# A change to a kernel

A Trainium2 kernel in raw Bass for eight cores. Each change is traced through the code before it is run; then its result is given, and at the end why.

## The inputs

From the reference program:

~~~python
kernel_name = 'mk_prb_d1_jaxref_2048_4ddb0f'
~~~

The reference program's inputs, by name, type and shape, before any split over the cores:

~~~text
L0_attn_x: float32 [4, 4096, 2048]
L0_attn_Wq: float32 [2048, 2048]
L0_attn_Wk: float32 [2048, 2048]
L0_attn_Wv: float32 [2048, 2048]
L0_attn_Wgk1: float32 [2048, 16]
L0_attn_Wgk2: float32 [16, 2048]
L0_attn_bgk2: float32 [2048]
L0_attn_Wg: float32 [2048, 2048]
L0_attn_gnorm_w: float32 [128]
L0_attn_Wo: float32 [2048, 2048]
L0_ffn_Wr: float32 [2048, 8]
L0_ffn_Wg: float32 [8, 2048, 1408]
L0_ffn_Wu: float32 [8, 2048, 1408]
L0_ffn_Wd: float32 [8, 1408, 2048]
L0_ffn_Sg: float32 [2048, 5632]
L0_ffn_Su: float32 [2048, 5632]
L0_ffn_Sd: float32 [5632, 2048]
L0_ffn_Wsg: float32 [2048, 1]
~~~

## The kernel

This version passes the check below. Parts that the changes do not touch are left out, as marked.

~~~python
import numpy as np
from contextlib import ExitStack
import ml_dtypes
import concourse.bass as bass
import concourse.mybir as mybir
from concourse.bass_utils import run_bass_kernel_spmd
F32 = mybir.dt.float32
BF16 = mybir.dt.bfloat16
I32 = mybir.dt.int32
AF = mybir.ActivationFunctionType
ALU = mybir.AluOpType
T = 2048
D = 2048
H = 16
DH = 128
NCH = T // 128
KB = D // 128
NT = T // 128
F = 1408
FB = F // 128
FS = 5632
NE = 8
NSH = FS // 128
TS = 256
NX = 23
SLOTS = NX * TS
NBLK = H + NSH
SKIP = float(1 << 20)
EPS = 1e-5
LNSCALE = float(np.log(np.float32(128.0) ** np.float32(-0.5)))
SQ128 = float(np.sqrt(np.float32(128.0)))
# ... lines 32 to 38 stand in the diff
        self.eng, self.sem, self.n, self.last = eng, sem, {}, None
    def settle(self):
        if self.last:
            self.eng.wait_ge(*self.last)
    def done(self, inst, sem=None):
        sem = sem or self.sem
        self.n[sem.name] = self.n.get(sem.name, 0) + 1
        self.last = (sem, self.n[sem.name])
        return inst.then_inc(sem, 1)
class Groups:
    def __init__(self, kinds, by_v, by_s):
        self.at = {g: i for i, g in enumerate(kinds)}
        self.kinds = kinds
        self.v, self.s = [], []
        nv = ns = 0
        for (k, _h, _q) in kinds:
            nv += k in by_v
            ns += k in by_s
            self.v.append(nv)
            self.s.append(ns)
def pre_groups():
    out = [("v", -1, tb) for tb in range(NT)] + [("z", 0, q) for q in range(4)]
    for h in range(H):
        for q in range(4):
            out.append(("k", h, q))
            if h + 1 < H:
                out.append(("z", h + 1, q))
        if h < H - 4:
            out += [("v", h, j) for j in range(4)]
    return out
def seg_groups():
    out = [("z", 0, q) for q in range(4)] + [(k, 0, q) for k in "kv" for q in range(4)]
# ... lines 71 to 78 left out
def build_nc():
    nc = bass.Bass("TRN2", target_bir_lowering=False)
    es = ExitStack()
    def din(name, shape, dt=F32):
        return nc.dram_tensor(name, list(shape), dt, kind="ExternalInput").ap()
    def sem(name):
        return es.enter_context(nc.semaphore(name))
    xseg = din("xseg", (T, D))
    xpre = din("xpre", (T, D))
# ... lines 88 to 92 left out
    wgk1_h = din("wgk1", (D, 16))
    wgk2_h = din("wgk2", (16, D))
    bgk2_h = din("bgk2", (D,))
    wgate_h = din("wgate", (H, 128, KB * DH))
    gnw_h = din("gnw", (DH,))
    wr_h = din("wr", (D, 8))
    wsg_h = din("wsg", (D, 1))
    egu_h = din("egu", (NE * FB * 128 * 2, KB * 128))
    ewd_h = din("ewd", (NE * F, D))
    sgu_h = din("sgu", (NSH, 128, 2 * KB * 128))
    wfin_h = din("wfin", (4, 128, NBLK * 512))
    y_out = nc.dram_tensor("y", [T, D], F32, kind="ExternalOutput").ap()
    def scratch(name, shape, dt):
        return nc.dram_tensor(name, list(shape), dt, kind="Internal").ap()
    act_hbm = scratch("act_scr", (NT, 128, NBLK, 128), BF16)
    xn_hbm = scratch("xn_scr", (T, D), BF16)
    xg_hbm = scratch("xg_scr", (SLOTS, D), BF16)
    yo_hbm = [scratch(f"yo_scr{i}", (SLOTS, 512), F32) for i in range(4)]
    eye_f_c = nc.inline_tensor(np.eye(16, dtype=np.float32), "eye_f").ap()
    eye_b_c = nc.inline_tensor(np.eye(128, dtype=ml_dtypes.bfloat16), "eye_b").ap()
    triu_c = nc.inline_tensor(np.triu(np.ones((128, 128), np.float32)), "triu").ap()
    zeros_c = nc.inline_tensor(np.zeros((128, 512), np.float32), "zeros512").ap()
    rk0 = np.zeros((128, NT * 9), np.float32)
    for e in range(8):
        rk0[:, e::9] = e
    rank0_c = nc.inline_tensor(rk0, "rank0").ap()
    tri_c = nc.inline_tensor(np.triu(np.ones((128, 128)), 1).astype(ml_dtypes.bfloat16), "tri_c").ap()
    xio = np.arange(NX, dtype=np.float32)[None, :].repeat(128, 0)
    xiota_c = nc.inline_tensor(np.ascontiguousarray(xio), "xiota_c").ap()
    row = np.arange(128, dtype=np.float32)[:, None] + 128.0 * np.arange(FB, dtype=np.float32)[None, :]
    rowb_c = nc.inline_tensor(np.ascontiguousarray(row), "rowb_c").ap()
# ... lines 124 to 130 stand in the diff
    z1_full, z1_rdy = sem("z1_full"), sem("z1_rdy")
    XP = dict(w_ld=[sem(f"xp_wld{i}") for i in range(3)], v_ld=[sem("xp_vld0"), sem("xp_vld1")],
              full=sem("xp_full"), pv=sem("xp_pv"), ps=sem("xp_ps"), ln=sem("xp_ln"),
              col=sem("xp_col"), e=sem("xp_e"), kt=sem("xp_kt"), kn=sem("xp_kn"), s_full=sem("xp_sfull"),
              s_in=sem("xp_sin"))
    SG = dict(w_ld=[sem(f"sg_wld{i}") for i in range(3)], full=sem("sg_full"), pv=sem("sg_pv"), ps=sem("sg_ps"),
              ln=sem("sg_ln"), col=sem("sg_col"), e=sem("sg_e"), tp_full=sem("sg_tpf"), tp_free=sem("sg_tpv"),
              su_full=sem("sg_suf"), su_free=sem("sg_suv"), state=sem("sg_state"))
    og_rs, rt_done = sem("og_rs"), sem("rt_done")
    og_st = [sem("og_st0"), sem("og_st1")]
    rt_sub, rt_exp = sem("rt_sub"), sem("rt_exp")
    ffg_full, ffu_full, ffs_done, ffh_done = sem("ffg_full"), sem("ffu_full"), sem("ffs_done"), sem("ffh_done")
    ff_ld = [sem(f"ff_ld{i}") for i in range(2)]
    ffh_st = [sem("ffh_st0"), sem("ffh_st1")]
    xn_st, zf_st = sem("xn_st"), sem("zf_st")
    sel_rdy, cnt_full, sc_ld, sc_st = sem("sel_rdy"), sem("cnt_full"), [sem("sc_ld0"), sem("sc_ld1")], sem("sc_st")
    xg_ld, xtr_full, xtr_free = [sem("xg_ld0"), sem("xg_ld1")], sem("xtr_full"), sem("xtr_free")
    egu_ld = [sem(f"egu_ld{i}") for i in range(FB)]
    ed_ld = sem("ed_ld")
    eg_full, eu_full, es_done, eh_done = sem("eg_full"), sem("eu_full"), sem("es_done"), sem("eh_done")
    ed_full, eo_done, yo_st = sem("ed_full"), sem("eo_done"), [sem("yo_st0"), sem("yo_st1")]
    wf_ld = [[sem(f"wf_ld{i}_{c}") for c in range(6)] for i in range(2)]
    act_ld, xr_ld = [sem(f"act_ld{i}") for i in range(3)], [sem(f"xr_ld{i}") for i in range(3)]
    yg_ld = [sem(f"yg_ld{i}") for i in range(3)]
    fa_full, fb_full, fa_add, fb_add, f_y = sem("fa_full"), sem("fb_full"), sem("fa_add"), sem("fb_add"), sem("f_y")
    y_st = [sem(f"y_st{i}") for i in range(3)]
    def sbl(name, shape, dt):
        return es.enter_context(nc.sbuf_tensor(name, list(shape), dt, side="left"))
    eye_fs = sbl("eye_fs", (16, 16), F32)
    eye_bs = sbl("eye_bs", (128, 128), BF16)
    cols = sbl("cols", (128, 8), F32)
    gnorm_c = sbl("gnorm_c", (128, 1), F32)
    idx_s = sbl("idx_s", (128, NT * 2), I32)
    idx_w = sbl("idx_w", (128, NX * FB), I32)
    idx_gu = [sbl(f"idx_gu{i}", (128, NX * FB), I32) for i in range(2)]
    gate2 = sbl("gate2", (128, NT * 2), F32)
    sgate_n = sbl("sgate_n", (128, NT), F32)
    xnT_es = ExitStack()
    def sbx(name, shape, dt):
        return xnT_es.enter_context(nc.sbuf_tensor(name, list(shape), dt, side="left"))
    triu_s = sbx("triu_s", (128, 128), F32)
    zeros_s = sbx("zeros_s", (128, 512), F32)
    S_in = sbx("S_in", (128, H * DH), F32)
    z1b = sbx("z1b", (32, T), BF16)
    wgk1_b = sbx("wgk1_b", (128, KB * 16), BF16)
    wgk2_b = sbx("wgk2_b", (32, D), BF16)
    wr9_hi = sbx("wr9_hi", (128, KB * 9), BF16)
    wr9_lo = sbx("wr9_lo", (128, KB * 9), BF16)
    bst = [sbx(f"bst{i}", (128, 24), F32) for i in range(2)]
    mv = [sbx(f"mv{i}", (128, 4), F32) for i in range(2)]
# ... lines 181 to 187 stand in the diff
    wr9_f = sb("wr9_f", (128, KB * 9), F32)
# ... lines 189 to 194 stand in the diff
    zmGp = sb("zmGp", (128, T), F32)
    wkr = [sb(f"wkr{i}", (128, KB * 128), BF16) for i in range(3)]
    wv4 = [sb(f"wv4_{i}", (128, KB * 512), BF16) for i in range(2)]
    zalp = sb("zalp", (128, T), F32)
    gtot = sb("gtot", (128, 1), F32)
    Ep = sb("Ep", (128, T), BF16)
    kwp = sb("kwp", (128, T), BF16)
    rsP.close()
    sb = on(rsFF)
    wguB = [sb(f"wguB{i}", (128, 2 * KB * 128), BF16) for i in range(2)]
    sgilF = sb("sgilF", (128, 512), F32)
    hsbF = [sb(f"hsbF{i}", (128, T), BF16) for i in range(2)]
    sb = on(rsLN)
    xnf = sb("xnf", (128, D), F32)
    xhi = [sb(f"xhi{i}", (128, D), BF16) for i in range(2)]
    xlo = [sb(f"xlo{i}", (128, D), BF16) for i in range(2)]
    loT = [sb(f"loT{i}", (128, D), BF16) for i in range(2)]
    lg_n = sb("lg_n", (128, NT * 9), F32)
    es_n = sb("es_n", (128, NT * 9), F32)
    rank_n = sb("rank_n", (128, NT * 9), F32)
    rk_init = sb("rk_init", (128, NT * 9), F32)
    s1_n = sb("s1_n", (128, NT), F32)
    m1v = sb("m1v", (128, NT), F32)
    tri_b = sb("tri_b", (128, 128), BF16)
    ones_b = sb("ones_b", (128, 128), BF16)
    sel_b = sb("sel_b", (128, NT * 8), BF16)
    r8 = [sb(f"r8_{i}", (128, NT * 8), F32) for i in range(5)]
    n8 = sb("n8", (128, 8), F32)
    blk8 = sb("blk8", (128, 8), F32)
    end8 = sb("end8", (128, 8), F32)
    pre8 = sb("pre8", (128, (NT + 1) * 8), F32)
# ... lines 226 to 230 left out
    rsLN.close()
    sb = on(rs1)
    wring = [sb(f"wring{i}", (128, KB * 128), BF16) for i in range(3)]
    zal, zmG = xt
# ... lines 235 to 247 left out
    sb = on(rsAT)
    xd = [sb(f"xd{i}", (128, D), BF16) for i in range(2)]
# ... lines 250 to 254 left out
    rsAT.close()
    rs1.close()
    xnT_es.close()
    rsFF.close()
    rs0.close()
    sb = on(rsW)
    eguw = [sb(f"eguw{i}", (128, 2 * KB * 128), BF16) for i in range(FB)]
    edw = sb("edw", (128, FB * D), BF16)
    xgl = [sb(f"xgl{i}", (128, 2 * D), BF16) for i in range(2)]
# ... lines 264 to 266 left out
    yo = [sb(f"yo{i}", (128, D), F32) for i in range(2)]
    rsW.close()
    sb = on(rsB)
# ... lines 270 to 275 left out
    with ExitStack() as p:
        ps_hi = [p.enter_context(nc.psum_tensor(f"ps_hi{i}", [128, 1024], BF16)) for i in range(2)]
        ps_z1 = [p.enter_context(nc.psum_tensor("ps_z1p", [16, 2048], F32))]
    with ExitStack() as p:
        ps_hs = [p.enter_context(nc.psum_tensor(f"ps_hs{i}", [128, 1024], BF16)) for i in range(2)]
        ps_lo = [p.enter_context(nc.psum_tensor(f"ps_lo{i}", [128, 1024], BF16)) for i in range(2)]
        ps_lg = p.enter_context(nc.psum_tensor("ps_lg", [128, 512], F32))
        ps_cnt = p.enter_context(nc.psum_tensor("ps_cnt", [128, 512], F32))
    with ExitStack() as p:
        ps_z1.append(p.enter_context(nc.psum_tensor("ps_z1s", [16, 2048], F32)))
    with ExitStack() as p:
        ps_pj = ps_ff + [p.enter_context(nc.psum_tensor(f"ps_pj{i}", [128, 512], F32)) for i in range(NPJ - 2)]
        ps_kt = [p.enter_context(nc.psum_tensor(f"ps_kt{i}", [128, 1024], BF16)) for i in range(2)]
        ps_S = p.enter_context(nc.psum_tensor("ps_S", [128, 512], F32))
    with ExitStack() as p:
        pj = [p.enter_context(nc.psum_tensor(f"ps_p{i}s", [128, 512], F32)) for i in range(2)]
        su = [p.enter_context(nc.psum_tensor(f"ps_su{i}s", [128, 512], F32)) for i in range(2)]
        tp = [p.enter_context(nc.psum_tensor(f"ps_tp{i}", [128, 1024], BF16)) for i in range(2)]
    with ExitStack() as p:
        ps_xt = [p.enter_context(nc.psum_tensor(f"ps_xt{i}", [128, 1024], BF16)) for i in range(2)]
        ps_xg = [p.enter_context(nc.psum_tensor(f"ps_xg{i}", [128, 512], F32)) for i in range(2)]
        ps_xu = [p.enter_context(nc.psum_tensor(f"ps_xu{i}", [128, 512], F32)) for i in range(2)]
    ps_xd = ps_ff
    with ExitStack() as p:
        ps_fa = [p.enter_context(nc.psum_tensor(f"ps_fa{i}", [128, 512], F32)) for i in range(3)]
        ps_fb = [p.enter_context(nc.psum_tensor(f"ps_fb{i}", [128, 512], F32)) for i in range(3)]
    GR = [Groups(pre_groups(), "zk", "v"), Groups(seg_groups(), "zkq", "gv")]
    def su_at(h, r):
        return 12 * h + r
    def tp_at(h, r):
        return 6 * h + r
    W_ORDER = [("k", 0), ("v", 0)] + [(kind, h + (kind in "kv")) for h in range(H) for kind in "qgkv"
# ... lines 308 to 314 stand in the diff
        3: [(XP["s_full"], H), (XP["s_in"], H), (XP["e"], H)],
        4: [(LN[1]["lg"], NT), (LN[1]["lcp"], 2 * NT), (LN[1]["lo"], NT), (LN[1]["cps"], 2 * NT)],
        5: [(cnt_full, 1), (rt_done, 1), (rt_exp, 1)],
        8: [(ffu_full, NQ), (ffh_done, NQ), (ffs_done, NQ), (SG["tp_free"], 6 * H), (SG["su_free"], 12 * H)],
        9: [(ed_full, 8 * NX), (eo_done, 8 * NX), (eh_done, FB * NX)],
    }
    def phase_wait(eng, n):
        for full, value in PHASE_END[n]:
            eng.wait_ge(full, value)
    def pe_hi(t, k, i):
        L, ps = LN[k], (ps_hi, ps_hs)[k]
        t.wait_ge(L["hi"], i + 1)
        for half in range(2):
            if i:
                if k:
                    t.wait_ge(L["cps"], 2 * (i - 1) + half + 1)
                else:
                    t.wait_ge((L["cpv"], L["cps"])[half], i)
            for j in range(8):
                kb = half * 8 + j
                last = t.transpose(ps[half][:, j * 128:(j + 1) * 128], xhi[i % 2][:, kb * 128:(kb + 1) * 128],
                                   eye_bs[:, :])
            last.then_inc(L["tr"], 1)
    def pe_lo(t, i):
        L = LN[1]
        t.wait_ge(L["lo"], i + 1)
        for half in range(2):
            if i:
                t.wait_ge(L["lcp"], 2 * (i - 1) + half + 1)
            for j in range(8):
                kb = half * 8 + j
                last = t.transpose(ps_lo[half][:, j * 128:(j + 1) * 128], xlo[i % 2][:, kb * 128:(kb + 1) * 128],
                                   eye_bs[:, :])
            last.then_inc(L["ltr"], 1)
    def pe_logits(t, i):
        L = LN[1]
        t.wait_ge(L["cps"], 2 * (i + 1))
        o = ps_lg[:, i * 9:(i + 1) * 9]
        for kb in range(KB):
            hi = xnT[:, kb * T + i * 128: kb * T + (i + 1) * 128]
            t.matmul(o, hi, wr9_hi[:, kb * 9:(kb + 1) * 9], start=(kb == 0), stop=False)
            t.matmul(o, hi, wr9_lo[:, kb * 9:(kb + 1) * 9], start=False, stop=False)
# ... lines 357 to 458 left out
    def pe_tp(t, n, src, off):
        if n >= 2:
            t.wait_ge(SG["tp_free"], n - 1)
        for j in range(8):
            last = t.transpose(tp[n % 2][:, j * 128:(j + 1) * 128], src[:, off + j * 128:off + (j + 1) * 128],
# ... lines 464 to 503 left out
    def pe_head(t, h):
        def ff(i):
            if i < NHQ[h]:
                pe_ffn(t, HEADQ[h] + i)
# ... lines 508 to 548 left out
    def pe_ffn(t, n):
        u, q = n // 4, n % 4
        t.wait_ge(ff_ld[u % 2], 16 * (u // 2 + 1))
        t.wait_ge(ffs_done, n)
        for kb in range(KB):
            last = t.matmul(ps_ff[0][:, :], wguB[u % 2][:, kb * 128:(kb + 1) * 128],
                            xnT[:, kb * T + q * 512: kb * T + (q + 1) * 512], start=(kb == 0), stop=(kb == KB - 1))
        last.then_inc(ffg_full, 1)
        t.wait_ge(ffh_done, n)
        for kb in range(KB):
            last = t.matmul(ps_ff[1][:, :], wguB[u % 2][:, (KB + kb) * 128:(KB + kb + 1) * 128],
                            xnT[:, kb * T + q * 512: kb * T + (q + 1) * 512], start=(kb == 0), stop=(kb == KB - 1))
        last.then_inc(ffu_full, 1)
        return last
    def pe_xt(t, x):
        t.wait_ge(xg_ld[x % 2], 16 * (x // 2 + 1))
        for r in range(4):
# ... lines 566 to 568 left out
            for j in range(8):
                kb = (r % 2) * 8 + j
                off = (r // 2) * D + kb * 128
# ... lines 572 to 588 left out
    def pe_dn(t, x):
        t.wait_ge(eh_done, FB * (x + 1))
        t.wait_ge(ed_ld, 16 * FB * (x + 1))
        for g in range(8 * x, 8 * x + 8):
            sub, dc = (g % 8) // 4, g % 4
            if g >= 2:
                t.wait_ge(eo_done, g - 1)
            for fb in range(FB):
                last = t.matmul(ps_xd[g % 2][:, :], hx[x % 2][:, fb * TS + sub * 128: fb * TS + (sub + 1) * 128],
                                edw[:, fb * D + dc * 512: fb * D + (dc + 1) * 512],
                                start=(fb == 0), stop=(fb == FB - 1))
            last.then_inc(ed_full, 1)
    def tensor_program(t):
        t.wait_ge(rt_ld, 80)
        t.wait_ge(const_ld, 80)
        t.transpose(ps_lg[:, 0:16], wsgT[:, :], eye_fs[0:16, 0:16]).then_inc(wsg_tr, 1)
        t.wait_ge(wr9_rdy, 1)
        for i in range(NT + 1):
            if i < NT:
                pe_hi(t, 0, i)
            if i and i % 4 == 0:
                t.wait_ge(LN[0]["cpv"], i)
                t.wait_ge(LN[0]["cps"], i)
                last = pe_z1(t, 0, i // 4 - 1)
        last.then_inc(z1_full, 1)
        phase_wait(t, 2)
        pe_prefix(t)
        phase_wait(t, 3)
        for i in range(NT + 1):
            if i < NT:
                pe_hi(t, 1, i)
            if i:
# ... lines 621 to 631 stand in the diff
        last.then_inc(z1_full, 1)
        pe_ffn(t, RT_Q)
        pe_ffn(t, RT_Q + 1)
        t.wait_ge(z1_rdy, 2)
        for q in range(4):
            pe_z(t, 0, q)
        for n in range(RT_Q + 2, RT_Q + Z1_Q):
            pe_ffn(t, n)
        for kind in "kv":
            for q in range(4):
                pe_proj(t, kind, 0, q)
        for h in range(H):
            pe_head(t, h)
        phase_wait(t, 8)
        pe_xt(t, 0)
        for x in range(NX):
            pe_gu(t, x)
            if x + 1 < NX:
                pe_xt(t, x + 1)
            pe_dn(t, x)
        phase_wait(t, 9)
        for g in range(4 * NT):
            dc, tb = g // NT, g % NT
            t.wait_ge(act_ld[g % 3], 16 * (g // 3 + 1))
            if g >= 3:
                t.wait_ge(fa_add, g - 2)
                t.wait_ge(fb_add, g - 2)
            for b in range(NBLK):
                if tb == 0 and b % 10 == 0:
                    t.wait_ge(wf_ld[dc % 2][b // 10], 16 * (dc // 2 + 1))
                o, first, final = (ps_fa, 0, H - 1) if b < H else (ps_fb, H, NBLK - 1)
                last = t.matmul(o[g % 3][:, :], actl[g % 3][:, b * 128:(b + 1) * 128],
                                wfin[dc % 2][:, b * 512:(b + 1) * 512], start=(b == first), stop=(b == final))
# ... lines 665 to 675 stand in the diff
        dv.done(v.bn_aggr(mv[i % 2][:, 0:2], bst[i % 2][:, :]), L["mv"])
    def ve_ln_pre(v, dv):
        L = LN[0]
        ve_stats(v, dv, 0, 0)
        for i in range(NT + 1):
            if i + 1 < NT:
                ve_stats(v, dv, 0, i + 1)
            if i < NT:
                m = mv[i % 2]
                v.wait_ge(L["rs"], i + 1)
                dv.settle()
                dv.done(v.scalar_tensor_tensor(m[:, 3:4], m[:, 0:1], -1.0, m[:, 2:3], ALU.mult, ALU.mult), L["nm"])
            if i:
                v.wait_ge(L["tr"], 2 * (i - 1) + 1)
                dv.done(v.tensor_copy(xnT_half(i - 1, 0), ps_half(ps_hi[0])), L["cpv"])
    def ve_xnf(v, dv, i):
        m = mv[i % 2]
        v.wait_ge(LN[1]["rs"], i + 1)
        dv.settle()
        dv.done(v.tensor_scalar(xnf[:, :], xt[i % 2][:, :], m[:, 0:1], m[:, 2:3], ALU.subtract, ALU.mult),
                LN[1]["nm"])
    def ve_ln_seg(v, dv):
        L = LN[1]
        ve_stats(v, dv, 1, 0)
        ve_xnf(v, dv, 0)
        for i in range(NT):
            if i + 1 < NT:
                ve_stats(v, dv, 1, i + 1)
            v.wait_ge(L["hi"], i + 1)
            if i >= 2:
                v.wait_ge(L["ltr"], 2 * (i - 1))
            dv.settle()
            dv.done(v.tensor_tensor(xlo[i % 2][:, :], xnf[:, :], xhi[i % 2][:, :], ALU.subtract), L["lo"])
# ... lines 709 to 816 left out
    def ve_osc(v, dv, h, b):
        m = su_at(h, 8 + b)
        v.wait_ge(og_rs, 4 * h + b + 1)
        rs = rstdall[:, 4 * b:4 * b + 4].rearrange("p (c o) -> p c o", o=1).to_broadcast([128, 4, 128])
        dv.done(v.tensor_tensor(oscp[b // 2][:, (b % 2) * 512:(b % 2 + 1) * 512].rearrange("p (c m) -> p c m", c=4),
                                su[m % 2][:, :].rearrange("p (c m) -> p c m", c=4), rs, ALU.mult), SG["su_free"])
# ... lines 823 to 830 left out
    def ve_head(v, dv, h):
        def ff(i):
            if i < NHQ[h]:
                ve_ffn(v, dv, HEADQ[h] + i)
# ... lines 835 to 861 left out
        ff(6)
        ve_osc(v, dv, h, 2)
        ff(7)
        ve_og(v, dv, h, 0)
        ve_osc(v, dv, h, 3)
        ff(8)
        ve_mul(v, dv, "k", h + 1, 0, kh, E2)
        ve_og(v, dv, h, 1)
        for q in range(1, 4):
            ve_mul(v, dv, "k", h + 1, q, kh, E2)
        ff(9)
        ff(10)
    def ve_ffn(v, dv, n):
        u, q = n // 4, n % 4
        v.wait_ge(ffs_done, n + 1)
        v.wait_ge(ffu_full, n + 1)
        if q == 0 and u >= 2:
            v.wait_ge(ffh_st[u % 2], 16 * (u // 2))
        dv.settle()
        dv.done(v.tensor_tensor(hsbF[u % 2][:, q * 512:(q + 1) * 512], ps_ff[1][:, :], sgilF[:, :],
                                ALU.mult), ffh_done)
    def ve_xt(v, dv, x):
        for r in range(4):
            n = 4 * x + r
            v.wait_ge(xtr_full, n + 1)
            if r == 0 and x >= 2:
                v.wait_ge(eu_full, FB * (x - 1))
            dst = xgT[x % 2][:, :].rearrange("p (k m) -> p k m", k=KB)[
                :, (r % 2) * 8:(r % 2) * 8 + 8, (r // 2) * 128:(r // 2 + 1) * 128]
            dv.done(v.tensor_copy(dst, ps_xt[n % 2][:, :].rearrange("p (k m) -> p k m", k=8)), xtr_free)
    def ve_router(v, dv):
# ... lines 893 to 900 stand in the diff
            dv.settle()
            op(v.tensor_tensor(m1v[:, :], m1v[:, :], lg_n[:, e::9], ALU.max))
        dv.settle()
# ... lines 904 to 909 stand in the diff
        op(v.reciprocal(sgate_n[:, :], sgate_n[:, :]))
        op(v.tensor_copy(s1_n[:, :], es_n[:, 0::9]))
# ... lines 912 to 921 stand in the diff
                dv.settle()
                op(v.tensor_tensor(rank_n[:, a::9], rank_n[:, a::9], m1v[:, :], ALU.add))
                op(v.tensor_tensor(rank_n[:, b::9], rank_n[:, b::9], m1v[:, :], ALU.subtract))
        dv.settle()
        rank3 = rank_n[:, :].rearrange("p (t e) -> p t e", e=9)[:, :, 0:8]
        es3 = es_n[:, :].rearrange("p (t e) -> p t e", e=9)[:, :, 0:8]
        def v3(a):
            return a.rearrange("p (t e) -> p t e", e=8)
        m0, m1, slot, w8, tmp8 = (r[:, :] for r in r8)
        op(v.memset(ones_b[:, :], 1.0))
        op(v.tensor_single_scalar(v3(m0), rank3, 0.0, ALU.is_equal))
        op(v.tensor_single_scalar(v3(m1), rank3, 1.0, ALU.is_equal))
        op(v.reciprocal(s1_n[:, :], s1_n[:, :]))
        op(v.memset(blk8[:, :], 0.0))
        dv.settle()
# ... lines 937 to 942 stand in the diff
        for j in range(T // TS):
            dv.settle()
            op(v.scalar_tensor_tensor(blk8[:, :], n8[:, :], float(TS * j), blk8[:, :], ALU.is_gt, ALU.add))
        dv.settle()
        op(v.tensor_copy(end8[:, :], blk8[:, :]))
        for e in range(1, 8):
            dv.settle()
            op(v.tensor_tensor(end8[:, e:e + 1], end8[:, e:e + 1], end8[:, e - 1:e], ALU.add))
        dv.settle()
        op(v.tensor_tensor(pre8[:, 0:8], end8[:, :], blk8[:, :], ALU.subtract))
        dv.settle()
        op(v.tensor_scalar_mul(pre8[:, 0:8], pre8[:, 0:8], float(TS)))
        for i in range(NT):
# ... lines 956 to 961 stand in the diff
            for src, dst in ((slot, slot2), (w8, gate2)):
                dv.settle()
                op(v.tensor_tensor(tmp8, m, src, ALU.mult))
                dv.settle()
# ... lines 966 to 977 stand in the diff
        op(v.tensor_scalar_mul(same[:, :], same[:, :], SKIP))
        dv.settle()
        op(v.scalar_tensor_tensor(ex[:, :], ex[:, :], float(F), same[:, :], ALU.mult, ALU.add))
        dv.settle()
        for fb in range(FB):
            op(v.tensor_scalar(idx_w[:, fb::FB], ex[:, :], rowb[:, fb:fb + 1], None, ALU.add))
        dv.settle()
        for i in range(2):
            op(v.tensor_scalar(idx_gu[i][:, :], idx_w[:, :], 2.0, float(i), ALU.mult, ALU.add),
               rt_done if i == 1 else None)
    def vector_program(v):
        dv = Own(v, v_own)
        dv.done(v.memset(cols[:, CEPS:CEPS + 1], EPS))
        dv.done(v.memset(cols[:, CE128:CE128 + 1], 128.0 * EPS))
        dv.done(v.memset(cols[:, CONE:CONE + 1], 1.0))
        dv.done(v.memset(cols[:, CLN:CLN + 1], LNSCALE))
        v.wait_ge(gnorm_ld, 16)
        v.wait_ge(const_ld, 80)
        dv.done(v.tensor_scalar_mul(gnorm_c[:, 0:1], gnorm_c[:, 0:1], SQ128))
        v.wait_ge(wsg_tr, 1)
        v.wait_ge(rt_ld, 80)
        w9 = wr9_f[:, :].rearrange("p (kb e) -> p kb e", kb=KB)
        dv.done(v.tensor_copy(w9[:, :, 0:8], wrf[:, :].rearrange("p (kb e) -> p kb e", kb=KB)))
        dv.done(v.tensor_copy(w9[:, :, 8:9], ps_lg[:, 0:16].rearrange("p (kb o) -> p kb o", o=1)))
        dv.settle()
        dv.done(v.tensor_copy(wr9_hi[:, :], wr9_f[:, :]))
        dv.settle()
        dv.done(v.tensor_tensor(wr9_lo[:, :], wr9_f[:, :], wr9_hi[:, :], ALU.subtract), wr9_rdy)
        ve_ln_pre(v, dv)
        ve_z1(v, dv, 0)
        phase_wait(v, 2)
# ... lines 1009 to 1015 left out
        ve_ffn(v, dv, RT_Q)
        ve_ffn(v, dv, RT_Q + 1)
# ... lines 1018 to 1020 left out
        for n in range(RT_Q + 2, RT_Q + Z1_Q):
            ve_ffn(v, dv, n)
# ... lines 1023 to 1037 left out
            if x + 1 < NX:
                ve_xt(v, dv, x + 1)
        phase_wait(v, 9)
        for g in range(4 * NT):
            tb = g % NT
            f = fo[g % 3][:, :]
            v.wait_ge(fa_full, g + 1)
            v.wait_ge(xr_ld[g % 3], 16 * (g // 3 + 1))
            if g >= 3:
                v.wait_ge(y_st[g % 3], 16 * (g // 3))
            dv.done(v.tensor_tensor(f, ps_fa[g % 3][:, :], xr[g % 3][:, :], ALU.add), fa_add)
            v.wait_ge(yg_ld[g % 3], 32 * (g // 3 + 1))
            for j in range(2):
                dv.settle()
                dv.done(v.scalar_tensor_tensor(f, yg[g % 3][:, j * 512:(j + 1) * 512],
                                               gate2[:, 2 * tb + j:2 * tb + j + 1], f, ALU.mult, ALU.add))
            v.wait_ge(fb_full, g + 1)
            dv.settle()
            dv.done(v.scalar_tensor_tensor(f, ps_fb[g % 3][:, :], sgate_n[:, tb:tb + 1], f, ALU.mult, ALU.add), fb_add)
    def sc_rs(s, sc, k, i):
        m = mv[i % 2]
        s.wait_ge(LN[k]["mv"], i + 1)
        sc.settle()
        sc.done(s.activation(m[:, 2:3], m[:, 1:2], AF.Ln, bias=cols[:, CEPS:CEPS + 1]))
        sc.settle()
        sc.done(s.activation(m[:, 2:3], m[:, 2:3], AF.Exp, scale=-0.5), LN[k]["rs"])
    def sc_ln_pre(s, sc):
        L = LN[0]
        for i in range(NT + 1):
            if i < NT:
                m = mv[i % 2]
                sc_rs(s, sc, 0, i)
# ... lines 1070 to 1076 stand in the diff
                sc.done(s.copy(xnT_half(i - 1, 1), ps_half(ps_hi[1])), L["cps"])
    def sc_hi_seg(s, sc, i):
        L = LN[1]
        s.wait_ge(L["nm"], i + 1)
        if i >= 2:
            s.wait_ge(L["tr"], 2 * (i - 1))
            s.wait_ge(L["lo"], i - 1)
            s.wait_ge(xn_st, 16 * (i - 1))
        sc.done(s.copy(xhi[i % 2][:, :], xnf[:, :]), L["hi"])
    def sc_lo_evac(s, sc, i):
        L = LN[1]
        for half in range(2):
            s.wait_ge(L["ltr"], 2 * i + half + 1)
            if half == 0 and i >= 2:
                s.wait_ge(L["lg"], i - 1)
            sc.done(s.copy(loT[i % 2][:, half * 1024:(half + 1) * 1024], ps_lo[half][:, :]), L["lcp"])
    def sc_ln_seg(s, sc):
        L = LN[1]
        sc_rs(s, sc, 1, 0)
        sc_hi_seg(s, sc, 0)
        for i in range(NT):
            if i + 1 < NT:
                sc_rs(s, sc, 1, i + 1)
            for half in range(2):
                s.wait_ge(L["tr"], 2 * i + half + 1)
                sc.done(s.copy(xnT_half(i, half), ps_half(ps_hs[half])), L["cps"])
            if i:
                sc_lo_evac(s, sc, i - 1)
            if i + 1 < NT:
                sc_hi_seg(s, sc, i + 1)
        sc_lo_evac(s, sc, NT - 1)
# ... lines 1108 to 1113 left out
    def sc_xln(s, sc, h):
# ... lines 1115 to 1118 left out
        sc.done(s.activation(zalp[:, :], zalp[:, :], AF.Ln, bias=cols[:, CONE:CONE + 1]), XP["ln"])
    def sc_xe(s, sc, h):
        s.wait_ge(XP["col"], h + 1)
        sc.settle()
        sc.done(s.activation(Ep[:, :], zmGp[:, :], AF.Exp, scale=-1.0 / 16.0, bias=gtot[:, :]), XP["e"])
# ... lines 1124 to 1141 left out
    def sc_ln(s, sc, h):
# ... lines 1143 to 1148 left out
        sc.done(s.activation(zal[:, :], zal[:, :], AF.Ln, bias=cols[:, CONE:CONE + 1]), SG["ln"])
    def sc_e(s, sc, h):
# ... lines 1151 to 1155 left out
        sc.done(s.activation(E1[:, :], zmG[:, :], AF.Exp, scale=1.0 / 16.0, bias=cols[:, CLN:CLN + 1]), SG["e"])
# ... lines 1157 to 1168 left out
    def sc_sq(s, sc, h, b):
# ... lines 1170 to 1178 left out
        sc.done(s.activation(r, sscol[:, b * 4:b * 4 + 4], AF.Ln, bias=cols[:, CE128:CE128 + 1]))
        sc.settle()
        sc.done(s.activation(r, r, AF.Exp, scale=-0.5), og_rs)
    def sc_head(s, sc, h):
        def ff(i):
            if i < NHQ[h]:
                sc_ffn(s, sc, HEADQ[h] + i)
        ff(0)
        ff(1)
        sc_ln(s, sc, h + 1)
        ff(2)
        ff(3)
        ff(4)
        sc_e(s, sc, h + 1)
        for q in range(4):
            sc_g(s, sc, h, q)
        for b in range(3):
            sc_sq(s, sc, h, b)
            ff(5 + b)
        sc_sq(s, sc, h, 3)
        ff(8)
        for q in range(4):
            sc_v(s, sc, h + 1, q)
        ff(9)
        ff(10)
    def sc_ffn(s, sc, n):
        s.wait_ge(ffg_full, n + 1)
        if n:
            s.wait_ge(ffh_done, n)
        sc.settle()
        sc.done(s.activation(sgilF[:, :], ps_ff[0][:, :], AF.Silu), ffs_done)
    def scalar_program(s):
        sc = Own(s, s_own)
        s.wait_ge(wr9_rdy, 1)
        sc_ln_pre(s, sc)
        phase_wait(s, 2)
        sc_prefix(s, sc)
# ... lines 1216 to 1227 stand in the diff
        sc_ln(s, sc, 0)
        for n in range(RT_Q + 2, RT_Q + Z1_Q):
            sc_ffn(s, sc, n)
        sc_e(s, sc, 0)
        for q in range(4):
            sc_v(s, sc, 0, q)
        for h in range(H):
            sc_head(s, sc, h)
        phase_wait(s, 8)
        for x in range(NX):
            for fb in range(FB):
                r = FB * x + fb
                s.wait_ge(eg_full, r + 1)
                if r >= 2:
                    s.wait_ge(eh_done, r - 1)
                sc.done(s.activation(sgx[r % 2][:, :], ps_xg[r % 2][:, 0:TS], AF.Silu), es_done)
            for g in range(8 * x, 8 * x + 8):
                b, dc = (g // 4) % 2, g % 4
                s.wait_ge(ed_full, g + 1)
                if x and dc == 0:
                    s.wait_ge(yo_st[b], 64 * x)
                sc.done(s.copy(yo[b][:, dc * 512:(dc + 1) * 512], ps_xd[g % 2][:, :]), eo_done)
    def gp_w(g, kind, h):
        if h >= H:
            return
        w = W_AT[(kind, h)]
        if w >= 3:
            g.wait_ge(SG["full"], GR[1].at[W_ORDER[w - 3] + (3,)] + 1)
        g.dma_start(wring[w % 3][:, :], W_H[kind][h, :, :]).then_inc(SG["w_ld"][w % 3], 16)
    def gp_ffn(g, n0, n1):
        for n in range(n0, n1):
# ... lines 1259 to 1271 left out
    def gpsimd_program(g):
# ... lines 1273 to 1296 left out
        gp_ffn(g, 0, RT_Q)
# ... lines 1298 to 1301 left out
        gp_ffn(g, RT_Q, RT_Q + Z1_Q)
# ... lines 1303 to 1316 left out
        for x in range(NX):
# ... lines 1318 to 1320 left out
                    g.wait_ge(eu_full, r - FB + 1)
                for i in range(2):
                    g.indirect_dma_start(eguw[fb][:, i * KB * 128:(i + 1) * KB * 128], None, egu_h[:, :],
                                         bass.IndirectOffsetOnAxis(ap=idx_gu[i][:, r:r + 1], axis=0),
                                         bounds_check=last_half, oob_is_err=False).then_inc(egu_ld[fb], 16)
            if x:
                g.wait_ge(ed_full, 8 * x)
            for fb in range(FB):
                r = FB * x + fb
                g.indirect_dma_start(edw[:, fb * D:(fb + 1) * D], None, ewd_h[:, :],
                                     bass.IndirectOffsetOnAxis(ap=idx_w[:, r:r + 1], axis=0),
                                     bounds_check=last_row, oob_is_err=False).then_inc(ed_ld, 16)
        phase_wait(g, 9)
        g.wait_ge(yo_st[0], 64 * NX)
        g.wait_ge(yo_st[1], 64 * NX)
        for q in range(4 * NT):
            dc, tb = q // NT, q % NT
            if tb == 0:
                for d in ((0, 1) if dc == 0 else (dc + 1,)):
                    if d < 4:
                        if d >= 2:
                            g.wait_ge(fb_full, NT * (d - 1))
                        for c in range(6):
                            cols10 = slice(c * 5120, (c + 1) * 5120)
                            g.dma_start(wfin[d % 2][:, cols10], wfin_h[d, :, cols10]).then_inc(wf_ld[d % 2][c], 16)
            if q >= 3:
                g.wait_ge(fb_add, q - 2)
            for j in range(2):
                g.indirect_dma_start(yg[q % 3][:, j * 512:(j + 1) * 512], None, yo_hbm[dc][:, :],
                                     bass.IndirectOffsetOnAxis(ap=idx_s[:, 2 * tb + j:2 * tb + j + 1], axis=0)
                                     ).then_inc(yg_ld[q % 3], 16)
# ... lines 1352 to 1362 stand in the diff
            sy_xn(y, NT - 1)
    def sy_xn(y, i):
        y.wait_ge(LN[1]["hi"], i + 1)
        y.dma_start(xn_hbm[i * 128:(i + 1) * 128, :], xhi[i % 2][:, :]).then_inc(xn_st, 16)
    def sy_ffn(y, n0, n1):
        for n in range(n0, n1):
            if n % 4 == 3:
                u = n // 4
                y.wait_ge(ffh_done, n + 1)
                y.dma_start(act_hbm[:, :, H + u, :].rearrange("t p m -> p t m"),
                            hsbF[u % 2][:, :].rearrange("p (t m) -> p t m", t=NT)).then_inc(ffh_st[u % 2], 16)
    def sy_xd(y, tb):
        if tb >= NT:
            return
        if tb >= 2:
            y.wait_ge(sc_st, 32 * (tb - 1))
        y.dma_start(xd[tb % 2][:, :], xn_hbm[tb * 128:(tb + 1) * 128, :]).then_inc(sc_ld[tb % 2], 16)
    def sy_og(y, h, i):
        y.wait_ge(SG["tp_free"], tp_at(h, 4 + i) + 1)
        y.dma_start(act_hbm[8 * i:8 * i + 8, :, h, :].rearrange("t p m -> p t m"),
                    ogh[i][:, :].rearrange("p (t m) -> p t m", t=8)).then_inc(og_st[i], 16)
    def sync_program(y):
        y.dma_start(eye_fs[:, :], eye_f_c).then_inc(const_ld, 16)
        y.dma_start(eye_bs[:, :], eye_b_c).then_inc(const_ld, 16)
        y.dma_start(triu_s[:, :], triu_c).then_inc(const_ld, 16)
        y.dma_start(zeros_s[:, :], zeros_c).then_inc(const_ld, 16)
        y.dma_start(cols[:, CZ:CZ + 1], zcol_h).then_inc(const_ld, 16)
        y.dma_start(gnorm_c[:, 0:1], gnw_h.rearrange("(p o) -> p o", o=1)).then_inc(gnorm_ld, 16)
        sy_ln(y, 0, xpre)
        for i in range(SLOTS // 128):
            y.dma_start(xg_hbm[i * 128:(i + 1) * 128, :].rearrange("p (a d) -> p a d", a=2),
                        zeros_s[:, :].rearrange("p (o d) -> p o d", o=1).to_broadcast([128, 2, 512]).bitcast(BF16)
                        ).then_inc(zf_st, 16)
        y.wait_ge(LN[0]["hi"], NT)
        sy_ln(y, 1, xseg)
        phase_wait(y, 4)
        y.dma_start(rk_init[:, :], rank0_c).then_inc(rk_ld, 16)
        y.dma_start(tri_b[:, :], tri_c).then_inc(rk_ld, 16)
        y.dma_start(xiota[:, :], xiota_c).then_inc(rk_ld, 16)
        y.dma_start(rowb[:, :], rowb_c).then_inc(rk_ld, 16)
        sy_ffn(y, 0, RT_Q)
# ... lines 1404 to 1406 left out
        sy_ffn(y, RT_Q, RT_Q + Z1_Q)
# ... lines 1408 to 1453 left out
    with nc.Block() as block:
        @block.tensor
        def _(t):
            tensor_program(t)
        @block.vector
        def _(v):
            vector_program(v)
        @block.scalar
        def _(s):
            scalar_program(s)
        @block.gpsimd
        def _(g):
            gpsimd_program(g)
        @block.sync
        def _(y):
            sync_program(y)
    rsB.close()
    es.close()
    return nc
_NC_CACHE = []
def kernel(**inputs):
    x = np.ascontiguousarray(np.asarray(inputs["L0_attn_x"], dtype=np.float32))
    B, L, _ = x.shape
# ... lines 1477 to 1483 left out
    def pairs(g, u, nb):
        w = np.stack([g, u]).reshape(2, KB, 128, nb, 128)
        return np.ascontiguousarray(w.transpose(3, 2, 0, 1, 4)).reshape(nb, 128, 2 * KB * 128)
    eg, eu = arr("L0_ffn_Wg"), arr("L0_ffn_Wu")
    fin = np.concatenate([arr("L0_attn_Wo"), arr("L0_ffn_Sd")])
    base = {
# ... lines 1490 to 1502 left out
        "ewd": np.ascontiguousarray(arr("L0_ffn_Wd")).reshape(NE * F, D),
# ... lines 1504 to 1507 left out
    for c in range(8):
        b, s = c // 2, c % 2
        m = dict(base)
# ... lines 1511 to 1515 left out
    out = np.empty((B, L, D), np.float32)
# ... lines 1517 to 1520 left out
~~~

## The check

Each version is built for the chip and then run in the instruction-level simulator with its race detector on. The run must end, and the outputs must be finite and agree with the reference within bounds. A version can fail by a data race, a semaphore race, a deadlock, NaN or inf, wrong values, a read of memory that it has not written, or a refusal by the build. The simulator fills memory that was never written with NaN and refuses most reads of bytes that still belong to an earlier tile.

## Change 1, to the kernel above

~~~diff
--- before.py
+++ after.py
@@ -32,7 +32,7 @@
 CZ, CEPS, CE128, CONE, CLN = 0, 1, 2, 3, 4
 NU = NSH
 NQ = 4 * NU
-RT_Q, Z1_Q = 6, 4
+RT_Q, Z1_Q = 12, 4
 NPJ = 5
 class Own:
     def __init__(self, eng, sem):
@@ -124,7 +124,7 @@
     const_ld, gnorm_ld, rt_ld, rk_ld = sem("const_ld"), sem("gnorm_ld"), sem("rt_ld"), sem("rk_ld")
     v_own, s_own = sem("v_own"), sem("s_own")
     wsg_tr, wr9_rdy = sem("wsg_tr"), sem("wr9_rdy")
-    LN = [dict(x_ld=[sem(f"x_ld{b}{k}") for b in range(2)], mv=sem(f"ln_mv{k}"), rs=sem(f"ln_rs{k}"),
+    LN = [dict(x_ld=[sem(f"x_ld{b}{k}") for b in range(4 if k == "p" else 2)], mv=sem(f"ln_mv{k}"), rs=sem(f"ln_rs{k}"),
                nm=sem(f"ln_nm{k}"), hi=sem(f"ln_hi{k}"), tr=sem(f"ln_tr{k}"), cpv=sem(f"ln_cpv{k}"),
                cps=sem(f"ln_cps{k}"), lo=sem(f"ln_lo{k}"), ltr=sem(f"ln_ltr{k}"), lcp=sem(f"ln_lcp{k}"),
                lg=sem(f"ln_lg{k}")) for k in "ps"]
@@ -181,7 +181,7 @@
     xnT = sbx("xnT", (128, KB * T), BF16)
     def on(stack):
         return lambda name, shape, dt: stack.enter_context(nc.sbuf_tensor(name, list(shape), dt, side="right"))
-    rs0, rsI, rsP, rsFF, rs1, rsLN, rsAT, rsW, rsB = (ExitStack() for _ in range(9))
+    rs0, rsI, rsX, rsP, rsFF, rs1, rsLN, rsAT, rsW, rsB = (ExitStack() for _ in range(10))
     sb = on(rs0)
     xt = [sb("xt0", (128, D), F32), sb("xt1", (128, D), F32)]
     sb = on(rsI)
@@ -189,6 +189,10 @@
     wrf = sb("wrf", (128, KB * 8), F32)
     wsgT = sb("wsgT", (16, 128), F32)
     rsI.close()
+    sb = on(rsX)
+    xt4 = xt + [sb("xt2", (128, D), F32), sb("xt3", (128, D), F32)]
+    rsX.close()
+    xts = [xt4, xt]
     sb = on(rsP)
     kwn = sb("kwn", (128, T), BF16)
     vnat4 = [sb(f"vnat4_{i}", (128, NT * 512), BF16) for i in range(2)]
@@ -308,7 +312,7 @@
                                       if h + (kind in "kv") < H]
     W_AT = {w: i for i, w in enumerate(W_ORDER)}
     W_H = {"q": wq_h, "k": wk_h, "v": wv_h, "g": wgate_h}
-    NHQ = [11 if h < (NQ - RT_Q - Z1_Q) % H else 10 for h in range(H)]
+    NHQ = [(NQ - RT_Q - Z1_Q) // H + (h < (NQ - RT_Q - Z1_Q) % H) for h in range(H)]
     HEADQ = [RT_Q + Z1_Q + sum(NHQ[:h]) for h in range(H + 1)]
     PHASE_END = {
         2: [(LN[0]["cpv"], NT), (LN[0]["cps"], NT), (z1_rdy, 1)],
@@ -621,11 +625,13 @@
                 pe_lo(t, i - 1)
                 pe_logits(t, i - 1)
         phase_wait(t, 4)
-        for n in range(RT_Q):
+        for n in range(9):
             pe_ffn(t, n)
         t.wait_ge(sel_rdy, 1)
         t.matmul(ps_cnt[:, 0:NT * 8], tri_b[:, :], sel_b[:, :], start=True, stop=True)
         t.matmul(ps_cnt[:, NT * 8:2 * NT * 8], ones_b[:, :], sel_b[:, :], start=True, stop=True).then_inc(cnt_full, 1)
+        for n in range(9, RT_Q):
+            pe_ffn(t, n)
         phase_wait(t, 5)
         for n in range(4):
             last = pe_z1(t, 1, n)
@@ -665,11 +671,12 @@
                 if b == final:
                     last.then_inc(fa_full if b < H else fb_full, 1)
     def ve_stats(v, dv, k, i):
-        L = LN[k]
-        v.wait_ge(L["x_ld"][i % 2], 16 * (i // 2 + 1))
+        L, x = LN[k], xts[k]
+        nb = len(x)
+        v.wait_ge(L["x_ld"][i % nb], 16 * (i // nb + 1))
         dv.settle()
         for c in range(4):
-            dv.done(v.bn_stats(bst[i % 2][:, 6 * c:6 * c + 6], xt[i % 2][:, c * 512:(c + 1) * 512]))
+            dv.done(v.bn_stats(bst[i % 2][:, 6 * c:6 * c + 6], x[i % nb][:, c * 512:(c + 1) * 512]))
         if i >= 2:
             v.wait_ge(L["hi"], i - 1)
         dv.settle()
@@ -893,8 +900,6 @@
         op = dv.done
         dv.settle()
         op(v.tensor_copy(lg_n[:, :], ps_lg[:, 0:NT * 9]))
-        for n in range(RT_Q):
-            ve_ffn(v, dv, n)
         dv.settle()
         op(v.tensor_copy(m1v[:, :], lg_n[:, 0::9]))
         for e in range(1, 8):
@@ -904,6 +909,8 @@
         for i in range(NT):
             op(v.tensor_scalar_sub(es_n[:, i * 9:i * 9 + 9], lg_n[:, i * 9:i * 9 + 9], m1v[:, i:i + 1]),
                rt_sub if i == NT - 1 else None)
+        ve_ffn(v, dv, 0)
+        ve_ffn(v, dv, 1)
         v.wait_ge(rt_exp, 1)
         op(v.tensor_scalar_add(sgate_n[:, :], sgate_n[:, :], 1.0))
         dv.settle()
@@ -912,10 +919,13 @@
         for e in range(1, 8):
             dv.settle()
             op(v.tensor_tensor(s1_n[:, :], s1_n[:, :], es_n[:, e::9], ALU.add))
+        ve_ffn(v, dv, 2)
         v.wait_ge(rk_ld, 64)
         dv.settle()
         op(v.tensor_copy(rank_n[:, :], rk_init[:, :]))
         for a in range(8):
+            if a in (1, 2, 3, 4, 5):
+                ve_ffn(v, dv, 2 + a)
             for b in range(a + 1, 8):
                 dv.settle()
                 op(v.tensor_tensor(m1v[:, :], es_n[:, b::9], es_n[:, a::9], ALU.is_gt))
@@ -937,6 +947,7 @@
         op(v.tensor_tensor(sel_b[:, :], m0, m1, ALU.add), sel_rdy)
         for e in range(8):
             op(v.tensor_tensor(w8[:, e::8], es_n[:, e::9], s1_n[:, :], ALU.mult))
+        ve_ffn(v, dv, 8)
         v.wait_ge(cnt_full, 1)
         cum, tot = ps_cnt[:, 0:NT * 8], ps_cnt[:, NT * 8:2 * NT * 8]
         op(v.tensor_reduce(n8[:, :], tot.rearrange("p (t e) -> p e t", e=8), mybir.AxisListType.X, ALU.add))
@@ -956,6 +967,7 @@
             dv.settle()
             op(v.tensor_tensor(pre8[:, (i + 1) * 8:(i + 2) * 8], pre8[:, i * 8:(i + 1) * 8],
                                tot[:, i * 8:(i + 1) * 8], ALU.add))
+        ve_ffn(v, dv, 9)
         dv.settle()
         op(v.tensor_tensor(slot, cum, pre8[:, 0:NT * 8], ALU.add))
         for which, m in enumerate((m0, m1)):
@@ -966,12 +978,13 @@
                 op(v.tensor_reduce(dst[:, which::2], v3(tmp8), mybir.AxisListType.X, ALU.add))
         dv.settle()
         op(v.tensor_copy(idx_s[:, :], slot2[:, :]))
+        ve_ffn(v, dv, 10)
         op(v.memset(ex[:, :], 0.0))
-        v.wait_ge(rk_ld, 64)
         for e in range(7):
             dv.settle()
             op(v.scalar_tensor_tensor(ex[:, :], xiota[:, :], end8[:, e:e + 1], ex[:, :], ALU.is_ge, ALU.add))
         dv.settle()
+        ve_ffn(v, dv, 11)
         op(v.memset(same[:, 0:1], 0.0))
         op(v.tensor_tensor(same[:, 1:NX], ex[:, 1:NX], ex[:, 0:NX - 1], ALU.is_equal))
         dv.settle()
@@ -1070,7 +1083,7 @@
                 s.wait_ge(L["nm"], i + 1)
                 if i >= 2:
                     s.wait_ge(L["tr"], 2 * (i - 1))
-                sc.done(s.activation(xhi[i % 2][:, :], xt[i % 2][:, :], AF.Identity, bias=m[:, 3:4],
+                sc.done(s.activation(xhi[i % 2][:, :], xt4[i % 4][:, :], AF.Identity, bias=m[:, 3:4],
                                      scale=m[:, 2:3]), L["hi"])
             if i:
                 s.wait_ge(L["tr"], 2 * i)
@@ -1216,12 +1229,14 @@
         phase_wait(s, 3)
         sc_ln_seg(s, sc)
         phase_wait(s, 4)
-        for n in range(RT_Q):
-            sc_ffn(s, sc, n)
+        sc_ffn(s, sc, 0)
+        sc_ffn(s, sc, 1)
         s.wait_ge(rt_sub, 1)
         sc.settle()
         sc.done(s.activation(es_n[:, :], es_n[:, :], AF.Exp))
         sc.done(s.activation(sgate_n[:, :], lg_n[:, 8::9], AF.Exp, scale=-1.0), rt_exp)
+        for n in range(2, RT_Q):
+            sc_ffn(s, sc, n)
         phase_wait(s, 5)
         sc_ffn(s, sc, RT_Q)
         sc_ffn(s, sc, RT_Q + 1)
@@ -1352,11 +1367,10 @@
     def sy_ln(y, k, src):
         L = LN[k]
         for i in range(NT):
-            if i >= 2:
-                y.wait_ge((L["hi"], L["nm"])[k], i - 1)
-                if k:
-                    y.wait_ge(L["mv"], i - 1)
-            y.dma_start(xt[i % 2][:, :], src[i * 128:(i + 1) * 128, :]).then_inc(L["x_ld"][i % 2], 16)
+            nb = len(xts[k])
+            if i >= nb:
+                y.wait_ge((L["hi"], L["nm"])[k], i - nb + 1)
+            y.dma_start(xts[k][i % nb][:, :], src[i * 128:(i + 1) * 128, :]).then_inc(L["x_ld"][i % nb], 16)
             if k and i:
                 sy_xn(y, i - 1)
         if k:
~~~

### Trace

**Step 1. The hunks in order.**
- `RT_Q` goes from 6 to 12: the number of shared-expert quarters run beside the router.
- `x_ld` gets four semaphores for k == "p" and two for "s".
- `rsX` is a new right-side stack, opened after `rsI.close()`. It holds `xt2`, `xt3`, each (128, 2048) F32 or 8192 B per partition, and is closed before `rsP`. `xts = [xt4, xt]`.
- `NHQ` becomes a general formula.
- `tensor_program`: nine quarters before `sel_rdy`, the rest after the count matmuls.
- `ve_stats`: buffers and semaphores indexed by `i % nb`.
- `ve_router`: one block of `ve_ffn` is split into calls 0 to 11 spread through the routing; a second `rk_ld` wait goes.
- `sc_ln_pre`: reads `xt4[i % 4]`.
- `scalar_program`: two quarters before the router's Exp, the others after.
- `sy_ln`: depth `nb`, and the `mv` wait goes for k = 1.

**Step 2. Quarter counts.** NQ = 4 * 44 = 176. The new remainder is 176 - 16 = 160, so `NHQ` is 10 for every head with remainder 0, and `ff(10)` is skipped throughout. HEADQ ends at 16 + 160 = 176. The old constant gave 166, ten each and six extra. Both counts close. RT_Q = 12 is a whole number of units, with stores at n = 3, 7 and 11.

**Step 3. Could the new router interleave deadlock?** The vector engine finishes 0 and 1, then 2, then `2 + a` for a = 1 to 5, that is 3 to 7, all before `sel_rdy`. `pe_ffn(8)` waits for `ffs_done` 8 and `ffh_done` 8, both reachable from quarters 0 to 7. PE then waits for `sel_rdy`, which follows the vector's quarter 7. `ve_ffn(8)` comes after `sel_rdy` and needs `ffu_full` 9, already issued by PE. `pe_ffn(9)` needs `ffh_done` 9, given by that call. Calls 9, 10 and 11 follow `cnt_full` and meet PE's 9 to 11.

On ScalarE, `sc_ffn(1)` needs `ffh_done` 1, from `ve_ffn(0)`, which stands after the `rt_sub` instruction and before the wait on `rt_exp`. ScalarE reaches `rt_sub` after quarter 1, and `ve_ffn(1)` needs only that. No cycle appears. The loads in `gp_ffn` are left out, so their own waits are not judged.

**Step 4. Do the spread calls lose a settle?** `ve_ffn` runs `dv.settle()` before its own multiply, so the preceding router instruction has completed. For example, `pre8` is settled inside `ve_ffn(9)`, and `ex` is settled just before `ve_ffn(11)`. After each call, the next dependent instruction either has its producer already settled or settles on `ffh_done`. The first `v.wait_ge(rk_ld, 64)`, before `rank_n` is copied, already covers `xiota` and `rowb`, so the removed second wait was redundant.

**Step 5. Does dropping `mv` from `sy_ln` uncover a read?** For k = 1, trip i = 2 waits for `nm` 1. `ve_xnf(0)` raises it after `rs` 1, which ScalarE raises after `mv` 1, and `bn_aggr` raised that after settling on the `bn_stats` reads of `xt0`. The chain covers both readers; it is the same at i = 15 with `nm` 14.

**Step 6. The four-deep ring in steady state.** For k = 0, trip i = 4 waits for `hi` 1, raised by the ScalarE read of `xt4[0]`, itself behind `nm`, `rs` and `mv` of tile 0. Trip 15 waits for `hi` 12, the reader of tile 11 in slot 3. `x_ld[i % 4]` reaches 16 * (i // 4 + 1), that is 64 at i = 15, with one load in flight per semaphore. Reuse among the ring's own tiles is ordered.

**Step 7. What else lies at `xt2`?** `rsI` holds three printed tensors:
- `wr9_f`, 16 * 9 * 4 = 576 B.
- `wrf`, 512 B.
- `wsgT`, 512 B.

They sit directly after `xt1` on the right side, 1600 B in all. `rsI.close()` releases that range, and `xt2` is then taken from the same point, 8192 B. `xt2` therefore covers all three `rsI` tensors, and the Python close orders nothing on the chip.

The question is whether the `xt2` load waits for the last use of those bytes. `sync_program` issues six constant loads and goes straight to `sy_ln(y, 0, xpre)`, with no wait. In `sy_ln`, trips i = 0 to 3 have `i < nb`, so `if i >= nb` skips the wait. Trip i = 2 therefore issues `y.dma_start(xts[k][i % nb][:, :], ...)` into `xt2` with nothing ahead of it.

**Step 8. The other side of the overlap.** The live uses are these:
- the `rt_ld` loads, which `t.wait_ge(rt_ld, 80)` and `v.wait_ge(rt_ld, 80)` await;
- PE's `t.transpose(ps_lg[:, 0:16], wsgT[:, :], ...)`;
- the vector copies from `wrf` and from `ps_lg` into `wr9_f`;
- `v.tensor_copy(wr9_hi[:, :], wr9_f[:, :])`, and the subtract that reads `wr9_f` and raises `wr9_rdy`.

The sync queue waits for none of `rt_ld`, `wsg_tr` or `wr9_rdy` before trip 2. Before the change, trip 2 went into `xt0` behind `hi` 1, and the next owner of the `rsI` bytes was `rsP`, used in the prefix after `phase_wait(…, 2)`.

Sharing a queue would not help. The Trainium skill's DMA page states that two DMAs through one engine are not ordered, and that the completion semaphore is the ordering available. Here the rivals also include PE and VectorE, which are independent processors. ScalarE's `s.wait_ge(wr9_rdy, 1)` holds back `hi`, which trip 2 no longer waits for. Lines that issue the `rt_ld` loads are left out, but they cannot put a wait into the fully printed start of the sync queue.

**Step 9. The far end of `rsX`.** `xt2` and `xt3` also overlie `kwn` and the start of `vnat4_0`. PE, VectorE and ScalarE enter the prefix after phase 2, whose `cpv` and `cps` counts of 16 follow every `hi`. That side is ordered for those engines.

**Step 10. Weighing.** The counts, the router interleave and the removed waits hold. The unordered write into `xt2` over `wrf`, `wsgT` and `wr9_f` stands on every schedule, because no chain of semaphores joins the two sides. Corrupt router weights could follow, but the race detector should report the overlap at the start of the run, before any output is compared. The forecast is a data race.

Verdict before the run: it fails with a data race (chance of passing: 4 in 100).

### Result

The version failed with a data race.

~~~text
RaceCondition: Single-core race (core 0)
WRITE(xt2) without proper synchronization with prior op WRITE(wrf) that updates rt_ld to 16, but this WRITE only waited on rt_ld >= 0. Both are SDMA packets (numbered per (queue, engine) ring, over the whole run, in the order their producers registered them): prior is packets on SWDGE queue 0 (qPoolDynamic) engines 0,1,2,3,4,5,6,7,8,9,10,11,12,13,14,15 (#0 on engine 0); current is packets on HWDGE queue of SP (qSPDynamicHW) engines 0,1,2,3,4,5,6,7,8,9,10,11,12,13,14,15 (#8 on engine 0): different DMA queues, and nothing but a waited semaphore orders packets across queues. Remedy: wait the earl [cut]
Prior Instruction I-44776 :  PL DMACopy out=[dt.float32@wrf_set:[[128, 128], [8, 16], [1, 8]]] in=[dt.float32@wr_set:[[8, 128], [1024, 16], [1, 8]]] queue=qPoolDynamic mode=Copy oob_is_err=True cce_op=AluOpType.bypass single_packet=False ant_dge_precooked=False  update:S[rt_ld]+=16
Current Instruction I-46504 :  SP DMACopy out=[dt.float32@xt2_set:[[2048, 128], [1, 2048]]] in=[dt.float32@xpre_set+524288:[[2048, 128], [1, 2048]]] queue=qSPDynamicHW mode=Copy oob_is_err=True cce_op=AluOpType.bypass single_packet=False ant_dge_precooked=True  update:S[x_ld2p]+=16
~~~

## Trying a fix

Steps 7 and 8 found this fault. The current write is the SP load of tile 2 (source offset 524288 = 256 * 2048) into `xt2`; the prior is Pool's `wrf` load on `rt_ld`. The cut remedy adds nothing needed. `wr9_rdy` at 1 follows every `rsI` load and reader; `xt3` starts beyond them.

~~~diff
--- before.py
+++ after.py
@@ -1371,4 +1371,6 @@
             if i >= nb:
                 y.wait_ge((L["hi"], L["nm"])[k], i - nb + 1)
+            elif i == 2:
+                y.wait_ge(wr9_rdy, 1)
             y.dma_start(xts[k][i % nb][:, :], src[i * 128:(i + 1) * 128, :]).then_inc(L["x_ld"][i % nb], 16)
             if k and i:
~~~

Only the prefix ring reaches the new branch. VectorE raises `wr9_rdy` after `rt_ld` 80, `wsg_tr` 1 and its settled reads of `wrf` and `wr9_f`, so all `rsI` uses precede the load. The constants that VectorE needs are already issued by SP, so no cycle appears. The remaining risk is a second fault in left-out loads, such as those of `gp_ffn` with twelve quarters, that the early stop hid. Chance of passing: 87 in 100.

The patched version passed the check.

The run confirms that the wait for `wr9_rdy` closes the reported race and that no second fault stops the check; the patched version was not run on a chip. It cures the fault and keeps the four-deep ring, giving up only the early issue of tile 2 and what follows it on the sync queue, tile 3 included. A wait before `sy_ln(y, 0, xpre)` would also serve, but hold tiles 0 and 1 too.

## Why change 1 failed

The rule that decides the case is, as the message puts it, that nothing but a waited semaphore orders packets across queues; the Trainium skill's DMA page gives the completion semaphore as the ordering available. Before the change, trip 2 wrote `xt0` and not the `rsI` bytes, and it waited for `hi` 1, which ScalarE raises after `wr9_rdy`.

A chip would be exposed too: both loads run unordered on the same engines, and PE and VectorE use the old tensors while `xt2` may be landing, so router weights could be overwritten (not run).

The trace in hindsight. The steps that decided it are 7 and 8, and both hold.

Recounted: 576 + 512 + 512 = 1600 B in all; 176 - 16 = 160, ten per head; `hi` 12 and `nm` 14 at trip 15.

Step 3 left `gp_ffn` unjudged, and step 8 set aside the unprinted `rt_ld` lines; the message shows the `wrf` load on qPoolDynamic. That the 80 of `rt_ld` also counts the `wsgT` load, and that no left-out line uses an `rsI` tensor after `wr9_rdy`, is not printed; the patch rests on both, and the passing run agrees with them. The patched version passed with the router interleave, the dropped `mv` wait and the removed second `rk_ld` wait in place, so together they fail nothing in the simulator. No second fault was named.

To carry over. When a ring is deepened with buffers taken from a just-closed stack, check that the first loads into the new slots, which skip the reuse wait, are ordered after every load, write and read of the tensors that held those bytes, for example by a wait of their own or by one that stands earlier on their queue.
